# A change to a kernel

A Trainium2 kernel in Tile for eight cores. Each change is traced through the code before it is run; then its result is given, and at the end why.

## The inputs

From the reference program:

~~~python
kernel_name = 'mk_perceiver_d1_seqx_r4_036f2e'
~~~

The reference program's inputs, by name, type and shape, before any split over the cores:

~~~text
x: bfloat16 [1, 128, 512]
ctx_2048: bfloat16 [1, 12544, 512]
mask_BxSxS2_ff0: bfloat16 [1, 128, 12544]
L0_xattn_wq: bfloat16 [512, 512]
L0_xattn_bq: bfloat16 [512]
L0_xattn_wk: bfloat16 [512, 512]
L0_xattn_bk: bfloat16 [512]
L0_xattn_wv: bfloat16 [512, 512]
L0_xattn_bv: bfloat16 [512]
L0_xattn_wo: bfloat16 [512, 512]
L0_xattn_bo: bfloat16 [512]
L0_attn_Wq: bfloat16 [512, 256]
L0_attn_Wk: bfloat16 [512, 256]
L0_attn_Wkg1: bfloat16 [512, 16]
L0_attn_Wkg2: bfloat16 [16, 256]
L0_attn_bkg2: bfloat16 [256]
L0_attn_Wv: bfloat16 [512, 512]
L0_attn_Wg: bfloat16 [512, 512]
L0_attn_bg: bfloat16 [512]
L0_attn_Wo: bfloat16 [512, 512]
L0_ffn_gate_w: bfloat16 [16, 512]
L0_ffn_wg: bfloat16 [16, 512, 256]
L0_ffn_wu: bfloat16 [16, 512, 256]
L0_ffn_wd: bfloat16 [16, 256, 512]
~~~

## The kernel

This version passes the check below.

~~~python
from contextlib import ExitStack
import concourse.bass as bass
import concourse.tile as tile
from concourse import mybir
F32 = mybir.dt.float32
BF16 = mybir.dt.bfloat16
ALU = mybir.AluOpType
ACTF = mybir.ActivationFunctionType
AX = mybir.AxisListType
ENG = mybir.EngineType
MAGIC = 12582912.0
SHIFT = 50.0
NK = 1568
NT = 13
KT = [(i * 128, 128) for i in range(12)] + [(1536, 32)]
LEAD = 4
GROUPS = [list(range(8))]
A8 = ("core_a", "core_b", "hbm")
SET_EXPLN = "natural_log_exp_and_others"
SET_TANH = "exp_and_others"
def input_shard_spec():
    return {
        "ctx_2048": (None, A8, None),
        "mask_BxSxS2_ff0": (None, None, A8),
        "L0_attn_Wq": (None, A8),
        "L0_attn_Wk": (None, A8),
        "L0_attn_Wv": (None, A8),
        "L0_attn_Wg": (None, A8),
        "L0_attn_Wkg2": (None, A8),
        "L0_attn_bkg2": (A8,),
        "L0_attn_bg": (A8,),
        "L0_attn_Wo": (A8, None),
        "L0_ffn_wg": (A8, None, None),
        "L0_ffn_wu": (A8, None, None),
        "L0_ffn_wd": (A8, None, None),
    }
def kernel(tc: tile.TileContext, ins: dict, outs: list) -> None:
    nc = tc.nc
    V, S, P, G = nc.vector, nc.scalar, nc.tensor, nc.gpsimd
    SY = nc.sync
    out = outs[0]
    pid = nc.gpsimd.partition_id()
    pid_sp = nc.sync.partition_id()
    with ExitStack() as es:
        const = es.enter_context(tc.sbuf_pool(name="const", bufs=1))
        tmp = es.enter_context(tc.sbuf_pool(name="tmp", bufs=2))
        wk_ps = es.enter_context(tc.psum_pool(name="wkps", bufs=2))
        ats = ExitStack()
        s_pool = ats.enter_context(tc.psum_pool(name="sps", bufs=1))
        o_pool = ats.enter_context(tc.psum_pool(name="ops", bufs=1))
        es.enter_context(tc.manual_schedule(engines={ENG.PE, ENG.DVE, ENG.Activation, ENG.Pool, ENG.SP}))
        made = {}
        def ct(shape, dt, name):
            if name not in made:
                made[name] = const.tile(shape, dt, name=name)
            return made[name]
        def ps(shape, dt, tag="w"):
            pool = {"s": s_pool, "o": o_pool, "w": wk_ps}[tag[0]]
            return pool.tile(shape, dt, name="pt", tag=tag)
        x_bf = ct([128, 512], BF16, "x_bf")
        wn = {nm: ct([128, 4, 512], BF16, nm + "_n") for nm in ("wo",)}
        wT = {nm: ct([128, 4, 512], BF16, "T_" + nm) for nm in ("wq", "wv", "wo")}
        ctx = ins["ctx_2048"][0]
        mask = ins["mask_BxSxS2_ff0"][0]
        mkT = ct([128, 12, 128], BF16, "mkT")
        m_tail = ct([128, 4, 32], BF16, "m_tail")
        brow = ct([8, 128], BF16, "brow")
        cparts = []
        def load_w(eng, nm):
            eng.dma_start(wn[nm][:], ins["L0_xattn_" + nm].rearrange("(a p) c -> p a c", p=128))
        def load_ctxT(a, b, eng=SY):
            t = ct([128, 4, b - a], BF16, f"ctxT{a}")
            eng.dma_start_transpose(t[:], ctx[a:b, :])
            cparts.append((a, b, t))
        def cT(k0, n):
            for a, b, t in cparts:
                if a <= k0 < b:
                    return t[:, :, k0 - a : k0 - a + n]
        wkh = [ct([128, 4, 256], BF16, f"wkh{i}") for i in range(2)]
        wqh = [ct([128, 2, 512], BF16, f"wqh{i}") for i in range(2)]
        wqv = ins["L0_xattn_wq"].rearrange("(a p) c -> p a c", p=128)
        SY.dma_start(x_bf[:], ins["x"][0])
        load_ctxT(0, 256, S)
        SY.dma_start_transpose(wkh[0][:], ins["L0_xattn_wk"][0:256, :])
        SY.dma_start_transpose(wkh[1][:], ins["L0_xattn_wk"][256:512, :])
        S.dma_start(wqh[0][:], wqv[:, 0:2, :])
        S.preload_act_table_set(SET_EXPLN)
        S.dma_start(wqh[1][:], wqv[:, 2:4, :])
        S.dma_start(brow[0:4], ins["L0_xattn_bq"].rearrange("(a p) -> a p", p=128))
        S.dma_start(brow[4:8], ins["L0_xattn_bk"].rearrange("(a p) -> a p", p=128))
        bvo = ct([1, 512], BF16, "bvo")
        load_ctxT(256, 512)
        SY.dma_start_transpose(wT["wv"][:], ins["L0_xattn_wv"][:, :])
        bv_b = ct([128, 512], BF16, "bv_b")
        SY.dma_start(bvo[:], ins["L0_xattn_bv"][:].unsqueeze(0))
        SY.dma_start(bv_b[:], ins["L0_xattn_bv"][:].unsqueeze(0).to_broadcast([128, 512]))
        SY.dma_start_transpose(mkT[:], mask[:, 0:1536])
        load_ctxT(512, 1024)
        load_w(SY, "wo")
        SY.dma_start(m_tail[:], mask[:, 1536:NK].unsqueeze(1).to_broadcast([128, 4, 32]))
        load_ctxT(1024, NK)
        gqk = ct([128, 4, 2, 32], BF16, "gqk")
        SY.dma_start(gqk[:, :, 0, :], ins["L0_attn_Wq"].rearrange("(a p) c -> p a c", p=128))
        SY.dma_start(gqk[:, :, 1, :], ins["L0_attn_Wk"].rearrange("(a p) c -> p a c", p=128))
        gvg = ct([128, 4, 2, 64], BF16, "gvg")
        SY.dma_start(gvg[:, :, 0, :], ins["L0_attn_Wv"].rearrange("(a p) c -> p a c", p=128))
        SY.dma_start(gvg[:, :, 1, :], ins["L0_attn_Wg"].rearrange("(a p) c -> p a c", p=128))
        wkg1 = ct([128, 4, 16], BF16, "wkg1")
        SY.dma_start(wkg1[:], ins["L0_attn_Wkg1"].rearrange("(a p) c -> p a c", p=128))
        wkg2 = ct([16, 32], BF16, "wkg2")
        SY.dma_start(wkg2[:], ins["L0_attn_Wkg2"][:, :])
        bkg2 = ct([32, 1], BF16, "bkg2")
        SY.dma_start(bkg2[:], ins["L0_attn_bkg2"].rearrange("(p a) -> p a", a=1), allow_slow_non_contiguous=True)
        bg_c = ct([64, 1], BF16, "bg_c")
        SY.dma_start(bg_c[:], ins["L0_attn_bg"].rearrange("(p a) -> p a", a=1), allow_slow_non_contiguous=True)
        gwo = ct([64, 512], BF16, "gwo")
        SY.dma_start(gwo[:], ins["L0_attn_Wo"][:, :])
        gate_n = ct([16, 512], BF16, "gate_n")
        SY.dma_start(gate_n[:], ins["L0_ffn_gate_w"][:, :])
        ewg = ct([128, 2, 4, 256], BF16, "ewg")
        ewu = ct([128, 2, 4, 256], BF16, "ewu")
        ewd = ct([128, 2, 2, 512], BF16, "ewd")
        for e in range(2):
            SY.dma_start(ewg[:, e], ins["L0_ffn_wg"][e].rearrange("(a p) i -> p a i", p=128))
            SY.dma_start(ewu[:, e], ins["L0_ffn_wu"][e].rearrange("(a p) i -> p a i", p=128))
            SY.dma_start(ewd[:, e], ins["L0_ffn_wd"][e].rearrange("(a p) h -> p a h", p=128))
        xbs = ct([128, 2, 128], BF16, "xbs")
        for g in range(4):
            SY.dma_start(xbs[32 * g : 32 * g + 32, 1, :], ins["L0_xattn_bo"][g * 128 : (g + 1) * 128].unsqueeze(0).to_broadcast([32, 128]))
            for i in range(2):
                SY.dma_start(xbs[32 * g + 16 * i : 32 * g + 16 * i + 16, 0, :], ins["x"][0, bass.ds(pid_sp * 16, 16), g * 128 : (g + 1) * 128])
        ident = ct([128, 128], BF16, "ident")
        G.memset(ident[:], 1.0)
        G.affine_select(out=ident[:], in_=ident[:], compare_op=ALU.is_equal, fill=0.0, base=0, pattern=[[-1, 128]], channel_multiplier=1)
        identf = ct([128, 128], F32, "identf")
        G.tensor_copy(identf[:], ident[:])
        ones_r = ct([1, 128], BF16, "ones_r")
        G.memset(ones_r[:], 1.0)
        Vt = ct([128, 13, 16, 33], BF16, "Vt")
        G.memset(Vt[:, :, :, 32:33], 1.0)
        triu = ct([128, 128], BF16, "triu")
        G.memset(triu[:], 1.0)
        G.affine_select(out=triu[:], in_=triu[:], compare_op=ALU.is_ge, fill=0.0, base=0, pattern=[[1, 128]], channel_multiplier=-1)
        sel32 = ct([128, 32], BF16, "sel32")
        a16 = ct([128, 64], F32, "a16")
        amat = ct([128, 128], F32, "amat")
        mask4 = ct([128, 4], F32, "mask4")
        qsel = ct([128, 4, 16], F32, "qsel")
        stmp = ct([128, 64], BF16, "stmp")
        G.tensor_tensor(stmp[:], ident[:, 0:64], ident[:, 64:128], ALU.add)
        G.tensor_tensor(stmp[:, 0:32], stmp[:, 0:32], stmp[:, 32:64], ALU.add)
        for i in range(2):
            G.tensor_tensor(sel32[:, 16 * i : 16 * i + 16], stmp[:, 0:16], stmp[:, 16:32], ALU.add)
        G.tensor_tensor(a16[:], identf[:, 0:64], identf[:, 64:128], ALU.add)
        G.tensor_tensor(a16[:, 0:32], a16[:, 0:32], a16[:, 32:64], ALU.add)
        G.memset(mask4[:], 1.0)
        G.affine_select(out=mask4[:], in_=mask4[:], compare_op=ALU.is_ge, fill=0.0, base=0, pattern=[[-32, 4]], channel_multiplier=1)
        G.affine_select(out=mask4[:], in_=mask4[:], compare_op=ALU.is_ge, fill=0.0, base=31, pattern=[[32, 4]], channel_multiplier=-1)
        G.tensor_tensor(qsel[:], a16[:, 0:16].unsqueeze(1).to_broadcast([128, 4, 16]), mask4[:].unsqueeze(2).to_broadcast([128, 4, 16]), ALU.mult)
        G.tensor_copy(amat[:].rearrange("p (b t) -> p b t", t=16), a16[:, 0:16].unsqueeze(1).to_broadcast([128, 8, 16]))
        def absmax(dst, src):
            V.tensor_reduce(out=dst, in_=src, axis=AX.X, op=ALU.max, apply_absolute_value=True)
        def scale_inv(s, inv):
            V.tensor_scalar(s, s, 1.0 / 127.0, 1e-8, ALU.mult, ALU.max)
            V.reciprocal(inv, s)
        def quant2(dst, t, eng=None):
            (eng or V).tensor_scalar(dst, t, MAGIC, 127.0, ALU.subtract, ALU.min)
        def evac_clip(dst, src):
            V.tensor_scalar(dst, src, -127.0, None, ALU.max)
        KTt = ct([128, 4, NK], BF16, "KTt")
        em = ct([128, 13, 128], BF16, "em")
        bcol = ct([128, 8], F32, "bcol")
        def stage_em(g):
            if g < 3:
                S.activation(em[:, 4 * g : 4 * g + 4, :], mkT[:, 4 * g : 4 * g + 4, :], ACTF.Exp)
            else:
                pm = ps([128, 128], BF16)
                P.transpose(pm[:], m_tail[:].rearrange("p g k -> p (g k)"), ident[:])
                S.activation(em[:, 12, :], pm[:], ACTF.Exp)
        def mm_K(t, gs=range(4), pt=None, tag="w"):
            k0, n = KT[t]
            if pt is None:
                pt = ps([128, 4, 128], F32, tag)
            for g in gs:
                for kc in range(4):
                    P.matmul(pt[:, g, :n], wkh[g // 2][:, kc, (g % 2) * 128 : (g % 2) * 128 + 128], cT(k0, n)[:, kc, :], start=(kc == 0), stop=(kc == 3))
            return pt
        def ev_K(t, pt, eng=None):
            k0, n = KT[t]
            if eng is S:
                for g in range(4):
                    S.activation(KTt[:, g, k0 : k0 + n], pt[:, g, :n], ACTF.Identity, bias=bcol[:, 4 + g : 5 + g])
                return
            V.tensor_tensor(KTt[:, :, k0 : k0 + n], pt[:, :, :n], bcol[:, 4:8].unsqueeze(2).to_broadcast([128, 4, n]), ALU.add)
        def mm_V(t, kcs=range(4), pt=None, tag="w"):
            k0, n = KT[t]
            if pt is None:
                pt = ps([128, 16, 32], F32, tag)
            for kc in kcs:
                P.matmul(pt[:n].rearrange("p h d -> p (h d)"), cT(k0, n)[:, kc, :], wT["wv"][:, kc, :], start=(kc == 0), stop=(kc == 3))
            return pt
        def ev_V(t, pt, eng=None):
            k0, n = KT[t]
            if eng is S:
                S.copy(Vt[:n, t, :, 0:32], pt[:n])
                G.tensor_tensor(Vt[:n, t, :, 0:32], Vt[:n, t, :, 0:32], bv_b[:n].rearrange("p (h d) -> p h d", d=32), ALU.add)
            else:
                V.tensor_tensor(Vt[:n, t, :, 0:32], pt[:n], bv_b[:n].rearrange("p (h d) -> p h d", d=32), ALU.add)
        mbad = ct([128, 4], F32, "mbad")
        msum = ct([128, 4], F32, "msum")
        mmax = ct([128, 512], BF16, "mmax")
        mcl = ct([128, 4, 512], BF16, "mcl")
        def mask_gap(c):
            src, n = (mkT[:, 4 * c : 4 * c + 4, :].rearrange("p a q -> p (a q)"), 512) if c < 3 else (m_tail[:, 0, :], 32)
            V.tensor_scalar(mcl[:, c, :n], src, -40.0, -250.0, ALU.min, ALU.max)
            S.activation(mcl[:, c, :n], mcl[:, c, :n], ACTF.Square, bias=145.0, accum_out=msum[:, c : c + 1])
        def mask_max():
            mv3 = mkT[:].rearrange("p (c a) q -> p c (a q)", c=3)
            V.tensor_tensor(mmax[:], mv3[:, 0], mv3[:, 1], ALU.max)
            V.tensor_tensor(mmax[:], mmax[:], mv3[:, 2], ALU.max)
            V.tensor_tensor(mmax[:, :32], mmax[:, :32], m_tail[:, 0, :], ALU.max)
            V.tensor_reduce(out=mbad[:, 0:1], in_=mmax[:], axis=AX.X, op=ALU.max)
        pt = ps([128, 128], F32, "o0")
        for _ in range(32):
            P.matmul(pt[:], ident[:], ident[:], start=True, stop=True)
        sw_o = ct([128, 4], F32, "sw_o")
        iw_o = ct([128, 4], F32, "iw_o")
        wot = ct([128, 4, 512], F32, "wot")
        woz = ct([128, 4, 512], BF16, "woz")
        sw_q = ct([128, 4], F32, "sw_q")
        iw_q = ct([128, 4], F32, "iw_q")
        wqt = ct([128, 4, 512], F32, "wqt")
        wqz = ct([128, 4, 512], BF16, "wqz")
        xqT = ct([128, 4, 128], BF16, "xqT")
        sxb = ct([128, 128], F32, "sxb")
        xn = ct([128, 512], F32, "xn")
        xq = ct([128, 512], BF16, "xq")
        sx = ct([128, 1], F32, "sx")
        ix = ct([128, 1], F32, "ix")
        def wq_scale(a, eng):
            if eng is S:
                S.activation(wqt[:, a, :], wqh[a // 2][:, a % 2, :], ACTF.Copy, scale=iw_q[:, a : a + 1], bias=MAGIC)
            else:
                G.tensor_scalar(wqt[:, a, :], wqh[a // 2][:, a % 2, :], iw_q[:, a : a + 1], MAGIC, ALU.mult, ALU.add)
        def wq_trans(a, tag):
            pt = ps([128, 4, 128], BF16, tag)
            for kc in range(4):
                P.transpose(pt[:, kc, :], wqz[:, a, kc * 128 : (kc + 1) * 128], ident[:])
            return pt
        pK0 = mm_K(0, range(2), None, "s0")
        pK1 = mm_K(1, range(2), None, "s2")
        pb = ps([128, 8], BF16, "s1")
        mm_K(0, range(2, 4), pK0)
        P.transpose(pb[:], brow[:], ident[:8, :8])
        mm_K(1, range(2, 4), pK1)
        st = ct([128, 6], F32, "lnst")
        V.bn_stats(st[:], x_bf[:])
        mv = ct([128, 2], F32, "lnmv")
        V.bn_aggr(mv[:], st[:])
        rs = ct([128, 3], F32, "lnrs")
        S.activation(rs[:, 0:1], mv[:, 1:2], ACTF.Ln, bias=1e-5)
        S.activation(rs[:, 1:2], rs[:, 0:1], ACTF.Exp, scale=-0.5)
        V.tensor_scalar(xn[:], x_bf[:], mv[:, 0:1], None, ALU.subtract)
        absmax(sx[:], xn[:])
        V.tensor_scalar(rs[:, 2:3], rs[:, 1:2], 1e8, None, ALU.mult)
        V.reciprocal(ix[:], sx[:])
        V.tensor_scalar(sx[:], sx[:], rs[:, 1:2], 1.0 / 127.0, ALU.mult, ALU.mult)
        V.tensor_scalar(ix[:], ix[:], 127.0, rs[:, 2:3], ALU.mult, ALU.min)
        V.tensor_scalar(xn[:], xn[:], ix[:], MAGIC, ALU.mult, ALU.add)
        quant2(xq[:], xn[:])
        V.tensor_scalar(sx[:], sx[:], 1e-8, None, ALU.max)
        S.copy(bcol[:], pb[:])
        ev_K(0, pK0, S)
        px = ps([128, 4, 128], BF16, "s3")
        for a in range(4):
            P.transpose(px[:, a, :], xq[:, a * 128 : (a + 1) * 128], ident[:])
        evac_clip(xqT[:], px[:])
        psx = ps([128, 128], F32, "o0")
        P.matmul(psx[:], sx[:].to_broadcast([128, 128]), identf[:], start=True, stop=True)
        ev_K(1, pK1, S)
        S.copy(sxb[:], psx[:])
        absmax(sw_q[:, 0:1], wqh[0][:, 0, :])
        absmax(sw_q[:, 1:2], wqh[0][:, 1, :])
        scale_inv(sw_q[:, 0:2], iw_q[:, 0:2])
        absmax(sw_q[:, 2:3], wqh[1][:, 0, :])
        absmax(sw_q[:, 3:4], wqh[1][:, 1, :])
        scale_inv(sw_q[:, 2:4], iw_q[:, 2:4])
        pK2 = mm_K(2)
        pK3 = mm_K(3)
        wq_scale(0, S)
        wq_scale(1, S)
        wq_scale(2, G)
        wq_scale(3, S)
        for a in range(4):
            quant2(wqz[:, a, :], wqt[:, a, :])
        ev_K(2, pK2, S)
        stage_em(0)
        pV0 = mm_V(0, [0], None, "o0")
        T = [wq_trans(0, "s1")]
        mm_V(0, [1], pV0)
        T.append(wq_trans(1, "s3"))
        mm_V(0, [2, 3], pV0)
        T.append(wq_trans(2, "s0"))
        T.append(wq_trans(3, "s2"))
        pV1 = mm_V(1, [0, 1], None, "o1")
        qf = ct([128, 4, 128], F32, "qf")
        QT = ct([128, 4, 128], BF16, "QT")
        for a in range(4):
            evac_clip(wT["wq"][:, :, a * 128 : (a + 1) * 128], T[a][:])
        for g, tag in enumerate(("s1", "s3", "s0", "s2")):
            pq = ps([128, 128], F32, tag)
            for kc in range(4):
                P.matmul(pq[:], wT["wq"][:, kc, g * 128 : (g + 1) * 128], xqT[:, kc, :], start=(kc == 0), stop=(kc == 3))
            V.scalar_tensor_tensor(qf[:, g, :], pq[:], sw_q[:, g : g + 1], sxb[:], ALU.mult, ALU.mult)
            S.activation(QT[:, g, :], qf[:, g, :], ACTF.Identity, bias=bcol[:, g : g + 1])
        mm_V(1, [2, 3], pV1)
        ev_K(3, pK3)
        ev_V(0, pV0)
        ev_V(1, pV1)
        scale = float(1.0 / (32.0 ** 0.5))
        o_ps = [o_pool.tile([128, 264], F32, name=f"o_ps{i}", tag=f"o{i}") for i in range(2)]
        prs = [ct([128, 4, 4, 128], BF16, f"pr{i}") for i in range(2)]
        VB = ct([128, 4, 4, 33], BF16, "VB")
        G.tensor_copy(VB[:, :, :, 32], mask4[:].unsqueeze(1).to_broadcast([128, 4, 4]))
        def stage_PV(t):
            k0, n = KT[t]
            pr = prs[t % 2]
            for j in range(4):
                for g in range(4):
                    h = 4 * g + j
                    P.matmul(
                        o_ps[h // 8][:, (h % 8) * 33 : (h % 8) * 33 + 33],
                        pr[:, j, g, :],
                        Vt[:, t, h, :],
                        start=(t == 0 and j == 0 and g % 2 == 0),
                        stop=False,
                        skip_group_check=True,
                    )
        def tail_PV():
            for j in range(4):
                for b in range(2):
                    P.matmul(
                        o_ps[b][:].rearrange("p (g j d) -> p g j d", g=2, j=4)[:, :, j, :],
                        prT[:, j, :],
                        VB[:, j, 2 * b : 2 * b + 2, :],
                        start=False,
                        stop=(j == 3),
                        skip_group_check=True,
                    )
        def wo_inv(a):
            scale_inv(sw_o[:, a : a + 2], iw_o[:, a : a + 2])
        def wo_q1(a):
            G.tensor_scalar(wot[:, a, :], wn["wo"][:, a, :], iw_o[:, a : a + 1], MAGIC, ALU.mult, ALU.add)
        def wo_q2(a):
            quant2(woz[:, a, :], wot[:, a, :])
        def wo_q3(a):
            V.tensor_scalar(woz[:, a, :], woz[:, a, :], -127.0, None, ALU.max)
            SY.dma_start_transpose(wT["wo"][:, :, a * 128 : (a + 1) * 128], woz[:, a, :])
        prT = ct([128, 4, 128], BF16, "prT")
        swoq = ct([128, 128], F32, "swoq")
        xbq = ct([128, 128], F32, "xbq")
        gateT = ct([128, 4, 18], BF16, "gateT")
        wkg = ct([128, 4, 32], BF16, "wkg")
        wkg1T = ct([16, 512], BF16, "wkg1T")
        def fill_misc1():
            pt = wk_ps.tile([128, 128], F32, name="pt", tag="w")
            for g in range(4):
                P.matmul(pt[32 * g : 32 * g + 32, :], sw_o[:, g : g + 1].to_broadcast([128, 32]), identf[:], start=True, stop=True, tile_position=(0, 32 * g))
            return pt
        def fill_misc2():
            pt = ps([128, 4, 16], BF16)
            for a in range(4):
                P.transpose(pt[:, a, :], gate_n[:, a * 128 : (a + 1) * 128], ident[:16, :16])
            S.copy(gateT[:, :, 0:16], pt[:])
            G.tensor_copy(gateT[:, :, 16:18], gateT[:, :, bass.ds(pid * 2, 2)])
        def fill_misc4():
            pt = ps([16, 4, 128], BF16)
            for a in range(4):
                P.transpose(pt[:, a, :], wkg1[:, a, :], ident[:])
            S.copy(wkg1T[:], pt[:].rearrange("p a c -> p (a c)"))
        def fill_misc3():
            pt = ps([128, 4, 32], F32)
            for a in range(4):
                P.matmul(pt[:, a, :], wkg1T[:, a * 128 : (a + 1) * 128], wkg2[:], start=True, stop=True)
            S.copy(wkg[:], pt[:])
        bkc = ct([32, 1], F32, "bkc")
        bgc = ct([64, 1], F32, "bgc")
        onesc = ct([128, 1], F32, "onesc")
        G.memset(onesc[:], 1.0)
        ones64 = ct([64, 1], BF16, "ones64")
        G.memset(ones64[:], 1.0 / 64)
        mvv = ct([128, 4], F32, "mvv")
        mask4s = ct([128, 4], F32, "mask4s")
        G.tensor_scalar(mask4s[:], mask4[:], 1.0 / 127.0, None, ALU.mult)
        def fill_small1():
            G.tensor_copy(bkc[:], bkg2[:])
            G.tensor_copy(bgc[:], bg_c[:])
            V.tensor_reduce(out=mvv[:], in_=gvg[:, :, 0, :], axis=AX.X, op=ALU.add)
            G.tensor_scalar(mvv[:], mvv[:], 1.0 / 64, None, ALU.mult)
        def fill_small2():
            G.tensor_tensor(gvg[:, :, 0, :], gvg[:, :, 0, :], mvv[:].unsqueeze(2).to_broadcast([128, 4, 64]), ALU.subtract)
        def wo_abs(a):
            absmax(sw_o[:, a : a + 1], wn["wo"][:, a, :])
        fillers = {
            0: lambda: (stage_em(1), wo_abs(0)),
            1: lambda: (wo_abs(1), wo_inv(0), wo_q1(0)),
            2: lambda: (wo_abs(2), wo_q1(1), stage_em(2)),
            3: lambda: wo_abs(3),
            4: lambda: (wo_inv(2), wo_q1(2), wo_q2(0)),
            5: lambda: (wo_q2(1), wo_q3(0)),
            6: lambda: (wo_q1(3), wo_q2(2), wo_q3(1)),
            7: lambda: (wo_q2(3), wo_q3(2)),
            8: lambda: (wo_q3(3), fill_small1()),
            9: lambda: stage_em(3),
            10: lambda: (fill_small2(), G.tensor_tensor(xbq[:], xbs[:, 0, :], xbs[:, 1, :], ALU.add)),
        }
        flat = []
        def add_tile(u):
            k0, n = KT[u]
            box = {}
            def piece_K(g):
                if g == 0:
                    box["K"] = ps([128, 4, 128], F32)
                for kc in range(4):
                    P.matmul(box["K"][:, g, :n], wkh[g // 2][:, kc, (g % 2) * 128 : (g % 2) * 128 + 128], cT(k0, n)[:, kc, :], start=(kc == 0), stop=(kc == 3))
                if g == 3:
                    return lambda: ev_K(u, box["K"])
            def piece_V(kc):
                if kc == 0:
                    box["V"] = ps([128, 16, 32], F32)
                P.matmul(box["V"][:n].rearrange("p h d -> p (h d)"), cT(k0, n)[:, kc, :], wT["wv"][:, kc, :], start=(kc == 0), stop=(kc == 3))
                if kc == 3:
                    ev_V(u, box["V"])
            def piece_VB():
                pv = ps([128, 4, 32], F32)
                for g in range(4):
                    P.matmul(pv[32 * g : 32 * g + 32].rearrange("p j d -> p (j d)"), ones_r[:, 0:32], bvo[:, g * 128 : (g + 1) * 128], start=True, stop=False, tile_position=(0, 32 * g), skip_group_check=True)
                for kc in range(4):
                    for g in range(4):
                        P.matmul(pv[32 * g : 32 * g + 32].rearrange("p j d -> p (j d)"), cT(k0, n)[:, kc, :], wT["wv"][:, kc, g * 128 : (g + 1) * 128], start=False, stop=(kc == 3), tile_position=(0, 32 * g), skip_group_check=True)
                V.tensor_tensor(VB[:, :, :, 0:32], pv[:].unsqueeze(2).to_broadcast([128, 4, 4, 32]), mask4[:].unsqueeze(1).unsqueeze(3).to_broadcast([128, 4, 4, 32]), ALU.mult)
            pK = [lambda g=g: piece_K(g) for g in range(4)]
            pV = [piece_VB] if u == NT - 1 else [lambda k=k: piece_V(k) for k in range(4)]
            return pK, pV
        flat += add_tile(2)[1] + add_tile(3)[1]
        for u in range(LEAD, 11):
            pK, pV = add_tile(u)
            flat += pK + pV
        (K11, V11), (K12, V12) = add_tile(11), add_tile(12)
        flat += K11 + K12 + V12 + V11
        n_loop = NT - 1
        total = len(flat)
        for t in range(n_loop):
            k0, n = KT[t]
            pr = prs[t % 2]
            sps = [s_pool.tile([128, 4, 128], F32, name="pt", tag=f"s{j}") for j in range(4)]
            for g in range(4):
                for j in range(4):
                    P.matmul(sps[j][:, g, :], KTt[32 * j : 32 * j + 32, g, k0 : k0 + n], QT[32 * j : 32 * j + 32, g, :], start=True, stop=True)
            def ex(j):
                S.activation(pr[:, j], sps[j][:], ACTF.Exp, bias=-SHIFT, scale=scale)
            def mul(j):
                (G if j == 0 or (j == 1 and t in (2, 4, 6, 8)) else V).tensor_tensor(pr[:, j], pr[:, j], em[:, t, :].unsqueeze(1).to_broadcast([n, 4, 128]), ALU.mult)
            cnt = 9 if t == 0 else 4 if t == 11 else ((total - 13) * t) // 10 - ((total - 13) * (t - 1)) // 10
            done = {"i": 0}
            def run(upto):
                while done["i"] < (cnt if t == 11 else cnt * upto // 4) and flat:
                    f = flat.pop(0)()
                    done["i"] += 1
                    if f:
                        f()
            ex(0)
            run(1)
            ex(1)
            mul(0)
            run(2)
            ex(2)
            mul(1)
            run(3)
            if t >= 1:
                stage_PV(t - 1)
            ex(3)
            mul(2)
            run(4)
            mul(3)
            if t in fillers:
                fillers[t]()
        k0, n = KT[NT - 1]
        sps = [s_pool.tile([128, 128], F32, name="pt", tag=f"s{j}") for j in range(4)]
        for g in range(4):
            for j in range(4):
                P.matmul(sps[j][32 * g : 32 * g + 32, :], KTt[32 * j : 32 * j + 32, g, k0 : k0 + n], QT[32 * j : 32 * j + 32, g, :], start=True, stop=True, tile_position=(32 * j, 32 * g), skip_group_check=True)
        for j in range(4):
            S.activation(prT[:, j, :], sps[j][:], ACTF.Exp, bias=-SHIFT, scale=scale)
        for b in range(2):
            V.tensor_tensor(prT[:, 2 * b : 2 * b + 2], prT[:, 2 * b : 2 * b + 2], em[:, 12, :].unsqueeze(1).to_broadcast([128, 2, 128]), ALU.mult)
        stage_PV(NT - 2)
        wtile = wk_ps.tile([128, 128], F32, name="pt", tag="w")
        for _ in range(4):
            P.matmul(wtile[:], ident[:], ident[:], start=True, stop=True, skip_group_check=True)
        tail_PV()
        for _ in range(10):
            P.matmul(wtile[:], ident[:], ident[:], start=True, stop=True, skip_group_check=True)
        o_sb = ct([128, 528], BF16, "o_sb")
        S.activation(o_sb[:, 0:264], o_ps[0][:], ACTF.Copy, bias=1e-30)
        V.tensor_scalar(o_sb[:, 264:528], o_ps[1][:], 1e-30, None, ALU.add)
        ats.close()
        tps = es.enter_context(tc.psum_pool(name="tps", bufs=5))
        def ps(shape, dt):
            return tps.tile(shape, dt, name="pt", tag="t")
        wt = {}
        def warm(n):
            if not wt:
                wt["t"] = tps.tile([128, 128], F32, name="pt", tag="wt", bufs=1)
            for _ in range(n):
                P.matmul(wt["t"][:], ident[:], ident[:], start=True, stop=True, skip_group_check=True)
        psw = fill_misc1()
        def a2a(dst, src):
            with tc.collective(replica_groups=GROUPS, shared_outs=[dst[:]], sems=1) as cc:
                inc = cc.remote_dma_broadcast_einops(dst[:], src[:], remote_sem=cc.sems[0], rearrange="R (S t) f -> S (R t) f", sizes={"S": 8})
                cc.wait_inc(cc.sems[0], inc, acquire=[dst[:]])
        def gather(dst, src):
            with tc.collective(replica_groups=GROUPS, shared_outs=[dst[:]], sems=1) as cc:
                inc = cc.remote_dma_broadcast_einops(dst[:], src[:], remote_sem=cc.sems[0], repeat="R p f -> S p R f")
                cc.wait_inc(cc.sems[0], inc, acquire=[dst[:]])
        def quad_sum(rx, n):
            pt = ps([128, n], F32)
            for g in range(4):
                P.matmul(pt[32 * g : 32 * g + 32, :], sel32[:], rx[:, g * n : (g + 1) * n], start=True, stop=True, tile_position=(0, 32 * g))
            return pt
        def tail(safe):
            o_rx = ct([128, 528], BF16, "o_rx")
            a2a(o_rx, o_sb)
            if safe is None:
                S.copy(swoq[:], psw[:])
                fill_misc2()
                fill_misc4()
                for c in range(4):
                    mask_gap(c)
            po = quad_sum(o_rx, 132)
            warm(15)
            po = po[:].rearrange("p (h d) -> p h d", d=33)
            rl = ct([128, 4], F32, "rl")
            oo = ct([128, 128], F32, "oo")
            V.reciprocal(rl[:], po[:, :, 32])
            V.tensor_tensor(oo[:].rearrange("p (h d) -> p h d", d=32), po[:, :, 0:32], rl[:].unsqueeze(2).to_broadcast([128, 4, 32]), ALU.mult)
            so = ct([128, 1], F32, "so")
            io = ct([128, 1], F32, "io")
            so4 = ct([128, 4], F32, "so4")
            absmax(so[:], oo[:])
            V.scalar_tensor_tensor(so4[:], so[:].to_broadcast([128, 4]), 127e-8, mask4s[:], ALU.max, ALU.mult)
            pt = ps([128, 4], F32)
            P.matmul(pt[:], amat[:], so4[:], start=True, stop=True)
            warm(13)
            V.tensor_reduce(out=so[:], in_=pt[:], axis=AX.X, op=ALU.max)
            V.reciprocal(io[:], so[:])
            V.tensor_scalar(oo[:], oo[:], io[:], MAGIC, ALU.mult, ALU.add)
            oq = ct([128, 128], BF16, "oq")
            quant2(oq[:], oo[:])
            oqT = ct([128, 128], BF16, "oqT")
            pt = ps([128, 128], BF16)
            P.transpose(pt[:], oq[:], ident[:])
            evac_clip(oqT[:], pt[:])
            if safe is None:
                fill_misc3()
            else:
                warm(4)
            pt = ps([128, 128], F32)
            for kc in range(4):
                for g in range(4):
                    P.matmul(pt[32 * g : 32 * g + 32, :], oqT[:, 32 * kc : 32 * kc + 32], wT["wo"][:, kc, g * 128 : (g + 1) * 128], start=(kc == 0), stop=(kc == 3), tile_position=(0, 32 * g), skip_group_check=True)
            x1 = ct([128, 128], F32, "x1")
            V.scalar_tensor_tensor(x1[:], pt[:], so[:], swoq[:], ALU.mult, ALU.mult)
            V.tensor_tensor(x1[:], x1[:], xbq[:], ALU.add)
            def ln_gather(src, nm):
                st = ct([128, 6], F32, nm + "st")
                V.bn_stats(st[:], src[:])
                st4 = ct([128, 4, 6], F32, nm + "st4")
                V.tensor_tensor(st4[:], mask4[:].unsqueeze(2).to_broadcast([128, 4, 6]), st[:].unsqueeze(1).to_broadcast([128, 4, 6]), ALU.mult)
                warm(18)
                pt = ps([128, 24], F32)
                P.matmul(pt[:], amat[:], st4[:].rearrange("p g s -> p (g s)"), start=True, stop=True)
                mv = ct([128, 2], F32, nm + "mv")
                V.bn_aggr(mv[:], pt[:])
                rs = ct([128, 1], F32, nm + "rs")
                S.activation(rs[:], mv[:, 1:2], ACTF.Ln, bias=1e-5)
                S.activation(rs[:], rs[:], ACTF.Exp, scale=-0.5)
                nrm = ct([128, 128], BF16, nm + "n")
                warm(15)
                V.tensor_scalar(nrm[:], src[:], mv[:, 0:1], rs[:], ALU.subtract, ALU.mult)
                pt = ps([128, 4, 32], BF16)
                P.transpose(pt[:].rearrange("p g u -> p (g u)"), nrm[:], ident[:])
                if nm == "n2":
                    S.preload_act_table_set(SET_TANH)
                w = 66 if nm == "n2" else 64
                snd = ct([128, w], BF16, nm + "s")
                if nm == "n2" and safe is None:
                    G.tensor_copy(snd[:, 64:66], fl[:].to_broadcast([128, 2]))
                V.tensor_copy(snd[:, 0:64].rearrange("p (g t) -> p g t", t=16), pt[:, :, 0:16])
                warm(18)
                rcv = ct([128, 8, w], BF16, nm + "r")
                gather(rcv, snd)
                return rcv[:, :, 0:64].rearrange("p r (g t) -> p g r t", g=4)
            nT = ln_gather(x1, "n1")
            if safe is None:
                mask_max()
                bad = ct([128, 4], F32, "bad")
                bad2 = ct([128, 4], F32, "bad2")
                fl = ct([128, 1], BF16, "fl")
                G.tensor_scalar(bad[:], rl[:], 1e-36, None, ALU.is_ge)
                G.tensor_scalar(bad2[:], rl[:], 1e24, None, ALU.is_le)
                G.tensor_tensor(bad[:], bad[:], bad2[:], ALU.mult)
                G.tensor_scalar(bad[:], bad[:], -1.0, 1.0, ALU.mult, ALU.add)
                G.tensor_tensor(bad[:, 0:2], bad[:, 0:2], bad[:, 2:4], ALU.add)
                G.tensor_scalar(mbad[:, 0:1], mbad[:, 0:1], 1.0, None, ALU.is_gt)
                G.tensor_scalar(mbad[:, 1:2], msum[:, 3:4], 32 * 11025.0, None, ALU.is_lt)
                G.tensor_scalar(msum[:, 0:3], msum[:, 0:3], 512 * 11025.0, None, ALU.is_lt)
                for c in range(3):
                    G.tensor_tensor(mbad[:, 0:1], mbad[:, 0:1], msum[:, c : c + 1], ALU.add)
                G.tensor_tensor(mbad[:, 0:1], mbad[:, 0:1], mbad[:, 1:2], ALU.add)
                G.tensor_tensor(bad[:, 0:1], bad[:, 0:1], mbad[:, 0:1], ALU.add)
                G.tensor_tensor(fl[:], bad[:, 0:1], bad[:, 1:2], ALU.add)
            pz = ps([32, 128], F32)
            for kc in range(4):
                P.matmul(pz[:], wkg[:, kc, :], nT[:, kc], start=(kc == 0), stop=(kc == 3))
            pg = ps([64, 128], F32)
            pv = ps([64, 128], F32)
            pqk = ps([32, 2, 128], F32)
            for dst, w, i in ((pg, gvg, 1), (pqk, gqk, 1), (pqk, gqk, 0), (pv, gvg, 0)):
                for kc in range(4):
                    P.matmul(dst[:, i, :] if dst is pqk else dst[:], w[:, kc, i, :], nT[:, kc], start=(kc == 0), stop=(kc == 3))
            az = ct([32, 128], F32, "az")
            zm = ct([32, 128], F32, "zm")
            gg = ct([64, 128], F32, "gg")
            sg = ct([64, 128], F32, "sg")
            S.activation(az[:], pz[:], ACTF.Abs, bias=bkc[:])
            V.tensor_scalar(zm[:], pz[:], bkc[:], 0.0, ALU.add, ALU.min)
            V.tensor_scalar(gg[:], pg[:], bgc[:], None, ALU.add)
            S.activation(az[:], az[:], ACTF.Exp, scale=-1.0)
            S.activation(az[:], az[:], ACTF.Ln, bias=1.0)
            S.activation(sg[:], gg[:], ACTF.Exp, scale=-1.0)
            gkc = ct([32, 128], F32, "gkc")
            V.tensor_tensor_scan(gkc[:], zm[:], az[:], 0.0, ALU.add, ALU.subtract)
            ep = ct([32, 128], F32, "ep")
            en = ct([32, 128], F32, "en")
            S.activation(en[:], gkc[:], ACTF.Exp, scale=-1.0 / 16)
            V.tensor_scalar(sg[:], sg[:], 3e38, None, ALU.min)
            S.activation(ep[:], gkc[:], ACTF.Exp, scale=1.0 / 16)
            vT = ct([64, 128], BF16, "vT")
            V.tensor_copy(vT[:], pv[:])
            qd = ct([32, 128], BF16, "qd")
            kd = ct([32, 128], BF16, "kd")
            V.scalar_tensor_tensor(kd[:], pqk[:, 1, :], 0.125, en[:], ALU.mult, ALU.mult)
            V.tensor_tensor(qd[:], pqk[:, 0, :], ep[:], ALU.mult)
            warm(6)
            pt = ps([128, 64], BF16)
            P.transpose(pt[:], vT[:], ident[:64, :64])
            vv = ct([128, 64], BF16, "vv")
            S.copy(vv[:], pt[:])
            S.activation(sg[:], sg[:], ACTF.Ln, bias=1.0)
            S.activation(sg[:], sg[:], ACTF.Exp, scale=-1.0)
            warm(5)
            pa = ps([128, 128], F32)
            P.matmul(pa[:], kd[:], qd[:], start=True, stop=True)
            AT = ct([128, 128], BF16, "AT")
            V.tensor_tensor(AT[:], pa[:], triu[:], ALU.mult)
            V.tensor_tensor(sg[:], sg[:], gg[:], ALU.mult)
            warm(5)
            pot = ps([64, 128], F32)
            P.matmul(pot[:], vv[:], AT[:], start=True, stop=True)
            pot2 = ps([64, 128], F32)
            P.matmul(pot2[:], vv[:], AT[:], start=True, stop=True)
            ogT = ct([64, 128], BF16, "ogT")
            V.tensor_tensor(ogT[:], pot[:], sg[:], ALU.mult)
            sq = ct([64, 128], BF16, "sq")
            va = ct([128, 1], F32, "va")
            S.activation(sq[:], pot2[:], ACTF.Square)
            warm(4)
            px = [ps([128, 256], F32) for _ in range(2)]
            pvar = ps([128, 1], F32)
            P.matmul(pvar[:], sq[:], ones64[:], start=True, stop=True)
            for i in range(2):
                P.matmul(px[i][:], ogT[:], gwo[:, i * 256 : (i + 1) * 256], start=True, stop=True)
            S.activation(va[:], pvar[:], ACTF.Ln, bias=1e-5)
            S.activation(va[:], va[:], ACTF.Exp, scale=-0.5)
            g_sb = ct([128, 512], BF16, "g_sb")
            S.activation(g_sb[:, 0:256], px[0][:], ACTF.Copy, scale=va[:])
            V.tensor_scalar(g_sb[:, 256:512], px[1][:], va[:], None, ALU.mult)
            g_rx = ct([128, 512], BF16, "g_rx")
            a2a(g_rx, g_sb)
            warm(18)
            pt = quad_sum(g_rx, 128)
            x2 = ct([128, 128], F32, "x2")
            V.tensor_tensor(x2[:], pt[:], x1[:], ALU.add)
            mT = ln_gather(x2, "n2")
            fli = None
            if safe is None:
                fl1 = ct([128, 1], F32, "fl1")
                V.tensor_reduce(out=fl1[:], in_=made["n2r"][:, :, 64], axis=AX.X, op=ALU.max)
                pf = wk_ps.tile([1, 1], F32, name="pt", tag="w")
                fli = ct([1, 1], mybir.dt.int32, "fli")
            pgu = [[ps([128, 2, 128], F32) for _ in range(2)] for _ in range(2)]
            def mm_gu(e, parts=(0, 1)):
                for i in parts:
                    wt = (ewg, ewu)[i]
                    for hf in range(2):
                        for kc in range(4):
                            P.matmul(pgu[e][i][:, hf, :], wt[:, e, kc, hf * 128 : (hf + 1) * 128], mT[:, kc], start=(kc == 0), stop=(kc == 3))
            plg = ps([18, 128], F32)
            for kc in range(4):
                P.matmul(plg[:], gateT[:, kc, :], mT[:, kc], start=(kc == 0), stop=(kc == 3))
            lgT = ct([18, 128], F32, "lgT")
            S.copy(lgT[:], plg[:])
            mm_gu(0, (0,))
            lg = wk_ps.tile([128, 18], F32, name="pt", tag="w")
            P.transpose(lg[:], lgT[:], identf[:18, :18])
            mm_gu(0, (1,))
            mm_gu(1)
            th = ct([128, 2, 2, 128], F32, "th")
            aT = ct([128, 2, 2, 128], BF16, "aT")
            m8 = ct([128, 8], F32, "m8")
            nm1 = ct([128, 1], F32, "nm1")
            exg = ct([128, 18], F32, "exg")
            e2 = ct([128, 1], F32, "e2")
            zs = ct([128, 1], F32, "zs")
            den = ct([128, 1], F32, "den")
            cw = ct([128, 2], F32, "cw")
            S.activation(th[:, 0], pgu[0][0][:], ACTF.Tanh, scale=0.5)
            V.max(m8[:], lg[:, 0:16])
            V.tensor_scalar(nm1[:], m8[:, 0:1], -1.0, None, ALU.mult)
            V.scalar_tensor_tensor(th[:, 0], th[:, 0], 1.0, pgu[0][0][:], ALU.add, ALU.mult)
            S.activation(e2[:], m8[:, 1:2], ACTF.Exp, bias=nm1[:])
            S.activation(exg[:, 16:18], lg[:, 16:18], ACTF.Exp, bias=nm1[:])
            S.activation(exg[:, 0:16], lg[:, 0:16], ACTF.Exp, bias=nm1[:], accum_out=zs[:])
            V.scalar_tensor_tensor(aT[:, 0], th[:, 0], 0.5, pgu[0][1][:], ALU.mult, ALU.mult)
            V.scalar_tensor_tensor(cw[:], lg[:, 16:18], m8[:, 1:2], exg[:, 16:18], ALU.is_ge, ALU.mult)
            V.tensor_scalar(den[:], zs[:], 1e-20, 1.0, ALU.mult, ALU.add)
            S.activation(th[:, 1], pgu[1][0][:], ACTF.Tanh, scale=0.5)
            py = [[ps([128, 256], F32) for _ in range(2)] for _ in range(2)]
            y_sb = [ct([128, 512], BF16, f"y_sb{e}") for e in range(2)]
            def mm_y(e):
                for i in range(2):
                    for hf in range(2):
                        P.matmul(py[e][i][:], aT[:, e, hf, :], ewd[:, e, hf, i * 256 : (i + 1) * 256], start=(hf == 0), stop=(hf == 1))
            mm_y(0)
            if safe is None:
                P.matmul(pf[:], fl1[:], onesc[:], start=True, stop=True)
            V.tensor_tensor(den[:], den[:], e2[:], ALU.add)
            V.scalar_tensor_tensor(th[:, 1], th[:, 1], 1.0, pgu[1][0][:], ALU.add, ALU.mult)
            V.reciprocal(den[:], den[:])
            V.scalar_tensor_tensor(aT[:, 1], th[:, 1], 0.5, pgu[1][1][:], ALU.mult, ALU.mult)
            V.tensor_scalar(cw[:], cw[:], den[:], None, ALU.mult)
            warm(2)
            mm_y(1)
            for e in range(2):
                S.activation(y_sb[e][:, 0:256], py[e][0][:], ACTF.Copy, scale=cw[:, e : e + 1])
                V.tensor_scalar(y_sb[e][:, 256:512], py[e][1][:], cw[:, e : e + 1], None, ALU.mult)
            if safe is None:
                V.tensor_scalar(fli[:], pf[:], 1.0, None, ALU.min)
            y_rx = [ct([128, 512], BF16, f"y_rx{e}") for e in range(2)]
            pr = [ps([16, 256], F32) for _ in range(2)]
            for g in range(4):
                P.matmul(pr[g // 2][:, (g % 2) * 128 : (g % 2) * 128 + 128], qsel[:, g, :], x2[:], start=(g % 2 == 0), stop=False, skip_group_check=True)
            warm(2)
            with tc.collective(replica_groups=GROUPS, shared_outs=[y[:] for y in y_rx], sems=2) as cc:
                incs = [cc.remote_dma_broadcast_einops(y_rx[e][:], y_sb[e][:], remote_sem=cc.sems[e], rearrange="R (S t) f -> S (R t) f", sizes={"S": 8}) for e in range(2)]
                for e in range(2):
                    cc.wait_inc(cc.sems[e], incs[e], acquire=[y_rx[e][:]])
            for e in range(2):
                for i in range(2):
                    P.matmul(pr[i][:], sel32[:, 0:16], y_rx[e][:, i * 256 : (i + 1) * 256], start=False, stop=(e == 1), skip_group_check=True)
            r16 = ct([16, 512], BF16, "r16")
            V.tensor_copy(r16[:, 0:256], pr[0][:])
            S.copy(r16[:, 256:512], pr[1][:])
            res = ct([128, 512], BF16, "res")
            with tc.collective(replica_groups=GROUPS, shared_outs=[res[:]], sems=1) as cc:
                inc = cc.remote_dma_broadcast_einops(res[:], r16[:], remote_sem=cc.sems[0], repeat="R t f -> S (R t) f")
                cc.wait_inc(cc.sems[0], inc, acquire=[res[:]])
            SY.dma_start(out[0], res[:])
            return fli
        fli = tail(None)
        flag = nc.values_load(fli[0:1, 0:1], min_val=0, max_val=1)
        with tc.If(flag > 0):
            mask_n = ct([128, NK], BF16, "mask_n")
            SY.dma_start(mask_n[:], mask[:, :])
            sc = ct([128, 512], F32, "sc")
            pn = ct([128, 512], BF16, "pn")
            pT = ct([128, 4, 128], BF16, "pT")
            cm = ct([128, 16, 4], F32, "cm")
            spans = [(0, 512), (512, 512), (1024, 512), (1536, 32)]
            def score(h, k0, n):
                g, j = h // 4, h % 4
                pt = ps([128, 512], F32)
                P.matmul(pt[:, :n], QT[32 * j : 32 * j + 32, g, :], KTt[32 * j : 32 * j + 32, g, k0 : k0 + n], start=True, stop=True)
                V.scalar_tensor_tensor(sc[:, :n], pt[:, :n], scale, mask_n[:, k0 : k0 + n], ALU.mult, ALU.add)
            for h in range(16):
                for i, (k0, n) in enumerate(spans):
                    score(h, k0, n)
                    V.tensor_reduce(out=cm[:, h, i : i + 1], in_=sc[:, :n], axis=AX.X, op=ALU.max)
            mx = ct([128, 16], F32, "mx")
            V.tensor_reduce(out=mx[:], in_=cm[:], axis=AX.X, op=ALU.max)
            mxr = ct([128, 8, 16], F32, "mxr")
            gather(mxr, mx)
            V.tensor_reduce(out=mx[:], in_=mxr[:].rearrange("p r h -> p h r"), axis=AX.X, op=ALU.max)
            for h in range(16):
                po = ps([128, 33], F32)
                for i, (k0, n) in enumerate(spans):
                    score(h, k0, n)
                    V.tensor_scalar(sc[:, :n], sc[:, :n], mx[:, h : h + 1], None, ALU.subtract)
                    if n == 32:
                        S.activation(pn[:, 0:128].rearrange("p (g k) -> p g k", k=32), sc[:, :n].unsqueeze(1).to_broadcast([128, 4, n]), ACTF.Exp)
                    else:
                        S.activation(pn[:, :n], sc[:, :n], ACTF.Exp)
                    pt = ps([128, 4, 128], BF16)
                    for c in range((n + 127) // 128):
                        P.transpose(pt[:, c, :], pn[:, c * 128 : c * 128 + 128], ident[:])
                        V.tensor_copy(pT[:, c, :], pt[:, c, :])
                        t = k0 // 128 + c
                        vh = Vt[:, t, h, :] if t < NT - 1 else VB[:, h % 4, h // 4, :]
                        P.matmul(po[:], pT[:, c, :], vh, start=(t == 0), stop=(t == NT - 1))
                V.tensor_copy(o_sb[:, h * 33 : h * 33 + 33], po[:])
            tail(True)
~~~

## The check

Each version is built for the chip and then run in the instruction-level simulator with its race detector on. The run must end, and the outputs must be finite and agree with the reference within bounds. A version can fail by a data race, a semaphore race, a deadlock, NaN or inf, wrong values, a read of memory that it has not written, or a refusal by the build. The simulator fills memory that was never written with NaN and refuses most reads of bytes that still belong to an earlier tile. Tile gives a tile its slot at its first write; tiles of one tag take their slots in the order in which the code first writes them, while other ready work may be reordered; a deadlock over slots is found when the kernel is built.

## Change 1, to the kernel above

~~~diff
--- before.py
+++ after.py
@@ -76,20 +76,22 @@
             for a, b, t in cparts:
                 if a <= k0 < b:
                     return t[:, :, k0 - a : k0 - a + n]
-        wkh = [ct([128, 4, 256], BF16, f"wkh{i}") for i in range(2)]
+        wkh = [ct([128, 2, 512], BF16, f"wkh{i}") for i in range(2)]
         wqh = [ct([128, 2, 512], BF16, f"wqh{i}") for i in range(2)]
+        wkv = ins["L0_xattn_wk"].rearrange("(a p) c -> p a c", p=128)
         wqv = ins["L0_xattn_wq"].rearrange("(a p) c -> p a c", p=128)
         SY.dma_start(x_bf[:], ins["x"][0])
-        load_ctxT(0, 256, S)
-        SY.dma_start_transpose(wkh[0][:], ins["L0_xattn_wk"][0:256, :])
-        SY.dma_start_transpose(wkh[1][:], ins["L0_xattn_wk"][256:512, :])
+        S.dma_start(wkh[0][:], wkv[:, 0:2, :])
+        load_ctxT(0, 256)
+        S.dma_start(wkh[1][:], wkv[:, 2:4, :])
         S.dma_start(wqh[0][:], wqv[:, 0:2, :])
+        S.dma_start(wqh[1][:], wqv[:, 2:4, :])
         S.preload_act_table_set(SET_EXPLN)
-        S.dma_start(wqh[1][:], wqv[:, 2:4, :])
-        S.dma_start(brow[0:4], ins["L0_xattn_bq"].rearrange("(a p) -> a p", p=128))
-        S.dma_start(brow[4:8], ins["L0_xattn_bk"].rearrange("(a p) -> a p", p=128))
+        load_ctxT(256, 512)
+        SY.dma_start(brow[0:4], ins["L0_xattn_bq"].rearrange("(a p) -> a p", p=128))
+        SY.dma_start(brow[4:8], ins["L0_xattn_bk"].rearrange("(a p) -> a p", p=128))
         bvo = ct([1, 512], BF16, "bvo")
-        load_ctxT(256, 512)
+        wkT = [ct([128, 4, 128], BF16, f"wkT{i}") for i in range(4)]
         SY.dma_start_transpose(wT["wv"][:], ins["L0_xattn_wv"][:, :])
         bv_b = ct([128, 512], BF16, "bv_b")
         SY.dma_start(bvo[:], ins["L0_xattn_bv"][:].unsqueeze(0))
@@ -183,7 +185,7 @@
                 pt = ps([128, 4, 128], F32, tag)
             for g in gs:
                 for kc in range(4):
-                    P.matmul(pt[:, g, :n], wkh[g // 2][:, kc, (g % 2) * 128 : (g % 2) * 128 + 128], cT(k0, n)[:, kc, :], start=(kc == 0), stop=(kc == 3))
+                    P.matmul(pt[:, g, :n], wkT[g][:, kc, :], cT(k0, n)[:, kc, :], start=(kc == 0), stop=(kc == 3))
             return pt
         def ev_K(t, pt, eng=None):
             k0, n = KT[t]
@@ -247,12 +249,22 @@
             for kc in range(4):
                 P.transpose(pt[:, kc, :], wqz[:, a, kc * 128 : (kc + 1) * 128], ident[:])
             return pt
-        pK0 = mm_K(0, range(2), None, "s0")
-        pK1 = mm_K(1, range(2), None, "s2")
-        pb = ps([128, 8], BF16, "s1")
-        mm_K(0, range(2, 4), pK0)
+        def wk_trans(a, tag):
+            pt = ps([128, 4, 128], BF16, tag)
+            for kc in range(4):
+                P.transpose(pt[:, kc, :], wkh[a // 2][:, a % 2, kc * 128 : (kc + 1) * 128], ident[:])
+            return pt
+        pk = [wk_trans(0, "o1"), wk_trans(1, "w")]
+        pK0 = mm_K(0, [0], None, "s0")
+        pK1 = mm_K(1, [0], None, "s2")
+        pk += [wk_trans(2, "w"), wk_trans(3, "s1")]
+        for g in range(1, 4):
+            mm_K(0, [g], pK0)
+            if g < 3:
+                mm_K(1, [g], pK1)
+        pb = ps([128, 8], BF16, "s3")
         P.transpose(pb[:], brow[:], ident[:8, :8])
-        mm_K(1, range(2, 4), pK1)
+        mm_K(1, [3], pK1)
         st = ct([128, 6], F32, "lnst")
         V.bn_stats(st[:], x_bf[:])
         mv = ct([128, 2], F32, "lnmv")
@@ -260,6 +272,8 @@
         rs = ct([128, 3], F32, "lnrs")
         S.activation(rs[:, 0:1], mv[:, 1:2], ACTF.Ln, bias=1e-5)
         S.activation(rs[:, 1:2], rs[:, 0:1], ACTF.Exp, scale=-0.5)
+        for a in range(4):
+            S.copy(wkT[a][:], pk[a][:])
         V.tensor_scalar(xn[:], x_bf[:], mv[:, 0:1], None, ALU.subtract)
         absmax(sx[:], xn[:])
         V.tensor_scalar(rs[:, 2:3], rs[:, 1:2], 1e8, None, ALU.mult)
@@ -422,7 +436,7 @@
                 if g == 0:
                     box["K"] = ps([128, 4, 128], F32)
                 for kc in range(4):
-                    P.matmul(box["K"][:, g, :n], wkh[g // 2][:, kc, (g % 2) * 128 : (g % 2) * 128 + 128], cT(k0, n)[:, kc, :], start=(kc == 0), stop=(kc == 3))
+                    P.matmul(box["K"][:, g, :n], wkT[g][:, kc, :], cT(k0, n)[:, kc, :], start=(kc == 0), stop=(kc == 3))
                 if g == 3:
                     return lambda: ev_K(u, box["K"])
             def piece_V(kc):
~~~

### Trace

1. The diff, hunk by hunk.
- Load hunk: `wkh[i]` changes from `[128, 4, 256]` to `[128, 2, 512]`, filled by plain DMAs from the new view `wkv`. `load_ctxT(0, 256)` moves from S to SY, `load_ctxT(256, 512)` moves earlier, and the two `brow` DMAs move to SY. `S.preload_act_table_set` goes behind `wqh[1]`. Four tiles `wkT0..3`, `[128, 4, 128]` BF16, are named in the `const` pool.
- `mm_K`: the stationary operand becomes `wkT[g][:, kc, :]`.
- Prologue: `wk_trans` is new, with PSUM tags "o1", "w", "w", "s1". The `mm_K(0)` and `mm_K(1)` calls are interleaved group by group, and `pb` moves from "s1" to "s3".
- LN hunk: four `S.copy(wkT[a][:], pk[a][:])` are added after the `Ln`/`Exp` pair.
- `piece_K`: the same change of operand as in `mm_K`.

2. Load shapes. `wkv` is `(a p) c -> p a c`, so `wkv[:, 0:2, :]` is `[128, 2, 512]` and equals `wkh[0]`; `wkv[:, 2:4, :]` equals `wkh[1]`. Output row 128a+p of wk lies at `wkh[a // 2][p, a % 2, :]`. Both halves are loaded ahead of `wk_trans` in the code. `x_bf`, `brow` and both early context parts keep a writer ahead of their readers. `cparts` still receives (0,256) first and (256,512) second, and `cT` searches by range. The transposing DMAs in this stretch now all issue from SY, so the move adds no second transposing stream. The Trainium skill's DMA page warns of two such streams corrupting each other; this hunk goes from two streams to one.

3. Does `wk_trans` give the layout that the matmuls expect? For a=0, kc=0 it transposes `wkh[0][:, 0, 0:128]`, giving partition = input column 0..127 and free = output row 0..127. For a=3, kc=3 it reads `wkh[1][:, 1, 384:512]`. The former operand was the DMA transpose of wk rows 0..255 for `wkh[0]` and 256..511 for `wkh[1]`, sliced by `(g % 2) * 128`: partition = column within block kc, free = row. The orientation is the same, so the arithmetic would be right once `wkT[a]` holds `pk[a]`. The PSUM tile is BF16 with BF16 input, and PE transposes write the input dtype, so that operand is legal. Rows are 128 elements of even length from a 4-byte boundary, so each element lands at its own address.

4. PSUM slots. `ps` with tag[0]=="o" goes to `o_pool`, "w" to `wk_ps` (bufs=2), "s" to `s_pool`. "o1" is fresh, since the warm matmuls used "o0". `pk[1]` and `pk[2]` occupy both "w" slots, `pk[3]` takes "s1", `pK0` "s0", `pK1` "s2" and `pb` "s3". Eight banks serve these tags, and none needs a second tenant inside the prologue. The next "w" tenant, `pK2`, and the next "s3" tenant, `px`, are first written after the copies and after `S.copy(bcol[:], pb[:])`. No slot shortage arises here.

5. Who writes `wkT` before its first read? In code order:
`pk = [wk_trans(0, "o1"), wk_trans(1, "w")]`
`pK0 = mm_K(0, [0], None, "s0")`
The first trip of that call, g=0, kc=0, executes `P.matmul(pt[:, 0, :128], wkT[0][:, 0, :], cT(0, 128)[:, 0, :], start=True, ...)`. A search for writers of `wkT` finds only `S.copy(wkT[a][:], pk[a][:])`, which stands in the LN hunk after `S.activation(rs[:, 1:2], ...)`. `ct` only names a tile; `wk_trans` writes `pk`, not `wkT`. No DMA or memset touches it.

6. Could the copy still come first by a tracked dependency? Tile derives RAW from the history of accesses as the code makes them. When the matmul is traced, the history of `wkT[0]` is empty, so no edge from a later copy to it can form. The copy traced later gets a WAR edge instead: it must follow the matmuls that read the tile. Manual scheduling names PE and Activation among its engines, and nothing printed reverses the trace order. So the first matmuls read before the copy.

7. The remaining trips. `mm_K(1, [0], None, "s2")` reads `wkT[0]`. The loop `for g in range(1, 4)` reads `wkT[1]` for tiles 0 and 1, `wkT[2]` for both, and `wkT[3]` for tile 0. `mm_K(1, [3], pK1)` reads `wkT[3]`. All 32 matmuls, 8 groups of 4, precede every copy. Only `pK2 = mm_K(2)`, `mm_K(3)` and the `piece_K` calls follow the copies and find valid data.

8. How does it appear? `const` holds one buffer per name and the `wkT` bytes have no earlier writer, so the contents are the NaN fill, or there is no slot at all, since a slot comes at the first write and that lies further on. A builder that made the matmul wait for the slot, while the copy waits for the matmul by WAR, would see a cycle; the printed lines do not settle that. The plain description is a read of memory never written. NaN in `KTt` through `ev_K(0, pK0, S)` would be a consequence met afterwards.

9. Remaining places. `S.copy` from PSUM BF16 to SBUF BF16 is a legal ScalarE read, element-aligned. `brow` rows 0:4 and 4:8 are written on SY before `P.transpose(pb[:], brow[:], ident[:8, :8])`. `wkT` adds 4 KiB per partition and `wkh` keeps its 4 KiB in total; that growth is small. `piece_K` runs long after the copies.

10. Weighing. The loads, layout and banks hold. The order of `mm_K(0, [0], ...)` ahead of the only writer of `wkT[0]` is certain on every schedule that respects the traced order, and it is met at the first K matmul. The forecast is a failure by reading unwritten bytes; a slot cycle at build, a builder refusal or reported NaN are the less likely faces of the same fault.

Verdict before the run: it reads memory that it has not written, or goes out of bounds (chance of passing: 4 in 100).

### Result

The version read memory that it had not written, or went out of bounds.

~~~text
concourse.bass_interp.WorkerFailure: Worker process crashed during simulation: 1 (exit code 1), 2 (exit code 1), 3 (exit code 1), 4 (exit code 1), 5 (exit code 1), 6 (exit code 1), 7 (exit code 1), 8 (exit code 1)
Worker 1 raised RuntimeError: Attempt to read data for sbuf tensor wkT0_140 (id: 21) accessed memory that's uninitialized
(The other workers' errors are in this exception's `raised`, and on stderr.)
~~~

## Trying a fix

Step 5 found this fault: `wkT0_140` in worker 1's message is `wkT[0]`, read by `mm_K(0, [0], None, "s0")` ahead of its only writer, the added `S.copy` loop. Each copy must stand between its transpose and its first matmul; for `wkT[1]` to `wkT[3]`, before the `range(1, 4)` loop.

~~~diff
--- before.py
+++ after.py
@@ -256,7 +256,11 @@
             return pt
         pk = [wk_trans(0, "o1"), wk_trans(1, "w")]
+        for a in range(2):
+            S.copy(wkT[a][:], pk[a][:])
         pK0 = mm_K(0, [0], None, "s0")
         pK1 = mm_K(1, [0], None, "s2")
         pk += [wk_trans(2, "w"), wk_trans(3, "s1")]
+        for a in range(2, 4):
+            S.copy(wkT[a][:], pk[a][:])
         for g in range(1, 4):
             mm_K(0, [g], pK0)
@@ -273,6 +277,4 @@
         S.activation(rs[:, 0:1], mv[:, 1:2], ACTF.Ln, bias=1e-5)
         S.activation(rs[:, 1:2], rs[:, 0:1], ACTF.Exp, scale=-0.5)
-        for a in range(4):
-            S.copy(wkT[a][:], pk[a][:])
         V.tensor_scalar(xn[:], x_bf[:], mv[:, 0:1], None, ALU.subtract)
         absmax(sx[:], xn[:])
~~~

Every `wkT[a]` is now written before any matmul that reads it, including those of `piece_K`. The order is acyclic: TensorE transposes, ScalarE copies, TensorE multiplies, and the `Ln` and `Exp` on ScalarE follow. The four copies still release "o1", both "w" slots and "s1" before their next tenants. The remaining risk is a second fault hidden in the changed loads or in the SBUF total, which grows by 4 KiB per partition; it looks small. Chance of passing: 92 in 100.

The patched version passed the check.

The pass confirms that no read of unwritten `wkT` bytes is left and that the added 4 KiB per partition fit; the patched version was not run on a chip. The patch cures the fault and keeps the plain loads and the TensorE transposes. It gives up one freedom: under the manual schedule the `Ln`/`Exp` pair now stands behind all four copies on ScalarE. No run tested either group of copies alone.

## Why change 1 failed

Tile builds dependencies from accesses in traced order, so a later copy cannot become the producer for an earlier matmul; at most it is held behind it as a write after a read. Before the change, the DMA transposes into `wkh[0]` and `wkh[1]` stood ahead of `mm_K(0, ...)` and protected these reads.

A chip would be harmed too (not run): the 32 prologue matmuls would use whatever bytes the `wkT` slots held before the copies, so K for tiles 0 and 1 could not be relied on.

The trace in hindsight. The forecast was right. Steps 5, 6 and 7 decided it, and they hold. Steps 8 and 10 left open a slot cycle at build or reported NaN as other faces; the result settles that the build went through and that the simulator stopped at the read. Step 8's remark on slots rested on a guess about the builder, and said so. The pass of the patched version agrees with what steps 2, 3, 4 and 9 found of the loads, layout, banks and space.

To carry over. When a DMA-loaded operand is replaced by one made on chip through PSUM and a copy, check that the copy into the new tile stands in the code before the first matmul that names it; Tile orders a read only after writes already traced.
